# Two graph propagations, relational messages, an LSTM step and an MLP

A Trainium2 kernel in raw Bass, and a series of changes to it. Each change is traced through the code, then its result is given.

The kernel makes three passes over 391 tiles of 128 edges: indirect DMAs gather source rows into `rows`, TensorE multiplies each tile by a selection block in `sel` that VectorE builds, and VectorE adds the product into a 32-column window of `acc`. ScalarE copies each finished 128-node chunk of `acc` to `sums`, and with TensorE and VectorE completes it by a dense product, by normalisation and relation messages, or by an LSTM step and an MLP. Before the passes `x` is normalised in five groups and stored to `table[0]` through three buffers in `rows`. Semaphores counted across passes and loop trips give the order between engines and DMAs. `disorder` sums three tests of the edge order; the checked edges are ordered by destination and raise none of them, so it is 0 and every engine takes the `If` branch, while `Else` would scan all 25 chunks for each tile.

## The inputs

The reference program's inputs, by name, type and shape:

~~~text
x: float32 [3125, 256]
src: int32 [50000]
dst: int32 [50000]
edge_type_2: int32 [50000]
edge_weight: float32 [50000]
L0_gnn_W1: float32 [256, 256]
L0_gnn_W2: float32 [256, 256]
L1_gnn_W_rel: float32 [2, 256, 256]
L1_gnn_b_rel: float32 [2, 256]
L1_gnn_W_ih: float32 [1024, 256]
L1_gnn_b_ih: float32 [1024]
L1_gnn_b_hh: float32 [1024]
L1_gnn_W1: float32 [128, 256]
L1_gnn_b1: float32 [128]
L1_gnn_W2: float32 [128, 128]
L1_gnn_b2: float32 [128]
L1_gnn_W3: float32 [256, 128]
L1_gnn_b3: float32 [256]
~~~

## The kernel

This version passes the check below.

~~~python
from contextlib import ExitStack
import numpy as np
import concourse.bass as bass
from concourse import mybir
F32 = mybir.dt.float32
I32 = mybir.dt.int32
ALU = mybir.AluOpType
ACT = mybir.ActivationFunctionType
AX_X = mybir.AxisListType.X
P = 128
N_NODES = 3125
N_EDGES = 50000
D = 256
K = D // P
CHUNKS = -(-N_NODES // P)
NODES = CHUNKS * P
LAST_ROWS = N_NODES - (CHUNKS - 1) * P
TILES = -(-N_EDGES // P)
BLOCK = 8
BLOCKS = -(-TILES // BLOCK)
COLS = BLOCKS * BLOCK
ROUND = 2 * BLOCK
ROUNDS = TILES // ROUND
TAIL = TILES - ROUNDS * ROUND
SPAN = 32
MARGIN = BLOCK
BANKS = 4
PROPS = 3
REL = 2
HALF = D // 2
EPS = 1e-5
GROUPS = 5
GC = CHUNKS // GROUPS
PAD_REL = REL
def build(nc, x, src_t, dst_t, dst_seq, rel_t, weight_t, w_prop1, w_prop2, w_rel_t, b_rel_cols, b_rel_row,
          w_ih_t, b_ih_cols, b_hh_cols, w_mlp1, b_mlp1, w_mlp2, b_mlp2, w_mlp3, b_mlp3, out):
    with ExitStack() as ctx:
        def sb(name, shape, dt=F32):
            return ctx.enter_context(nc.sbuf_tensor(name, shape, dt))
        def bank(name):
            return ctx.enter_context(nc.psum_tensor(name, [P, 512], F32))
        def sem(name):
            return ctx.enter_context(nc.semaphore(name))
        table = [nc.dram_tensor("table_hidden", (NODES, D), F32, kind="Internal").ap(),
                 nc.dram_tensor("table_mid", (NODES, D), F32, kind="Internal").ap(),
                 nc.dram_tensor("table_messages", (REL * NODES, D), F32, kind="Internal").ap()]
        nodes = sb("nodes", [P, CHUNKS * D])
        acc = sb("acc", [P, K, NODES])
        rows = sb("rows", [P, ROUND, D])
        src_idx = sb("src_idx", [P, COLS], I32)
        msg_idx = sb("msg_idx", [P, COLS], I32)
        dst_i = sb("dst_i", [P, COLS], I32)
        rel_i = sb("rel_i", [P, COLS], I32)
        weight = sb("weight", [P, COLS])
        known = sb("known", [P, COLS])
        dst_f = sb("dst_f", [P, COLS])
        dst_off = sb("dst_off", [P, COLS])
        seq_i = sb("seq_i", [P, TILES + 1], I32)
        seq_f = sb("seq_f", [P, TILES + 1])
        steps = sb("steps", [P, TILES])
        idx_stage = sb("idx_stage", [P, ROUND], I32)
        sel = sb("sel", [P, ROUND, SPAN])
        sel_wide = sb("sel_wide", [P, P])
        iota_i = sb("iota_i", [P, NODES], I32)
        iota_f = sb("iota_f", [P, NODES])
        final_cols = sb("final_cols", [P, ROUNDS - 1])
        final_i = sb("final_i", [P, ROUNDS - 1], I32)
        zeros = sb("zeros", [P, K, P])
        ones = sb("ones", [P, P])
        identity = sb("identity", [P, P])
        eps = sb("eps", [P, 1])
        flags = sb("flags", [P, 4])
        flag_sum = sb("flag_sum", [P, 1])
        far = sb("far", [P, ROUNDS - 1])
        disorder = sb("disorder", [P, 1], I32)
        w_prop = [sb("w_prop1_sb", [P, K, D]), sb("w_prop2_sb", [P, K, D])]
        w_rel = sb("w_rel_sb", [P, REL, K, D])
        b_rel_c = sb("b_rel_c", [P, REL * K])
        b_rel_r = sb("b_rel_r", [1, REL * D])
        w_ih = sb("w_ih_sb", [P, K, 4 * D])
        b_ih = sb("b_ih_sb", [P, 4 * K])
        b_hh = sb("b_hh_sb", [P, 4 * K])
        b_gate = sb("b_gate", [P, 4 * K])
        w1 = sb("w1_sb", [P, K, HALF])
        b1 = sb("b1_sb", [HALF, 1])
        w2 = sb("w2_sb", [HALF, HALF])
        b2 = sb("b2_sb", [HALF, 1])
        w3 = sb("w3_sb", [HALF, D])
        b3 = sb("b3_sb", [1, D])
        sums = sb("sums", [P, K, P])
        out_rows = [sb("out_rows0", [P, REL, D]), sb("out_rows1", [P, REL, D])]
        bn = sb("bn", [P, CHUNKS, 6])
        mean_var = sb("mean_var", [P, CHUNKS, 2])
        std = sb("std", [P, CHUNKS])
        rstd = sb("rstd", [P, CHUNKS])
        shift = sb("shift", [P, CHUNKS])
        hidden = sb("hidden", [P, D])
        hidden_t = sb("hidden_t", [P, K, P])
        rel1_t = sb("rel1_t", [P, REL, K, P])
        gate_i = sb("gate_i", [P, K, P])
        gate_g = sb("gate_g", [P, K, P])
        gate_o = sb("gate_o", [P, K, P])
        cell = sb("cell", [P, K, P])
        cell_tanh = sb("cell_tanh", [P, K, P])
        lstm_t = sb("lstm_t", [P, K, P])
        mlp1_t = sb("mlp1_t", [HALF, P])
        mlp2_t = sb("mlp2_t", [HALF, P])
        tile_ps = [bank(f"tile_ps{i}") for i in range(BANKS)]
        iota_ps = bank("iota_ps")
        ps_a, ps_b, ps_c = bank("ps_a"), bank("ps_b"), bank("ps_c")
        iota_cols = iota_ps[:, 0:BLOCK * SPAN].rearrange("p (t n) -> p t n", n=SPAN)
        one_hot = iota_ps[:, BLOCK * SPAN:2 * BLOCK * SPAN].rearrange("p (t n) -> p t n", n=SPAN)
        edges_in, seq_in, weights_in = sem("edges_in"), sem("seq_in"), sem("weights_in")
        x_in = [sem(f"x_in{g}") for g in range(GROUPS)]
        iota_made, const_made, zero_made, identity_made = (
            sem("iota_made"), sem("const_made"), sem("zero_made"), sem("identity_made"))
        settled = sem("settled")
        iota_ready, bias_ready = sem("iota_ready"), sem("bias_ready")
        edge_step = sem("edge_step")
        starts_ready, flags_ready, disorder_summed, path_ready = (
            sem("starts_ready"), sem("flags_ready"), sem("disorder_summed"), sem("path_ready"))
        group_bn, group_stats, group_std, group_rstd, group_shift, group_hidden = (
            sem("group_bn"), sem("group_stats"), sem("group_std"), sem("group_rstd"), sem("group_shift"),
            sem("group_hidden"))
        hidden_stored = [sem(f"hidden_stored{g}") for g in range(GROUPS)]
        table_stored = [sem(f"table_stored{p}") for p in range(PROPS)]
        staged = [sem(f"staged{h}") for h in range(2)]
        gathered = [sem(f"gathered{s}") for s in range(ROUND)]
        hot_ready, sel_ready, product_done, added = (
            sem("hot_ready"), sem("sel_ready"), sem("product_done"), sem("added"))
        wide_staged, wide_gathered, wide_sel, wide_product, wide_added = (
            sem("wide_staged"), sem("wide_gathered"), sem("wide_sel"), sem("wide_product"), sem("wide_added"))
        sums_ready, acc_cleared, dense_done = sem("sums_ready"), sem("acc_cleared"), sem("dense_done")
        rows_ready = sem("rows_ready")
        x2_ready, bn_ready, stats_ready, std_ready, rstd_ready, shift_ready, hidden_ready = (
            sem("x2_ready"), sem("bn_ready"), sem("stats_ready"), sem("std_ready"), sem("rstd_ready"),
            sem("shift_ready"), sem("hidden_ready"))
        turned, turned_copied, rel1_done, rel1_ready, rel2_done = (
            sem("turned"), sem("turned_copied"), sem("rel1_done"), sem("rel1_ready"), sem("rel2_done"))
        gates_ready, cell_ready, cell_tanh_ready, lstm_ready = (
            sem("gates_ready"), sem("cell_ready"), sem("cell_tanh_ready"), sem("lstm_ready"))
        mlp1_done, mlp1_ready, mlp2_done, mlp2_ready, mlp3_done, y_ready, y_stored = (
            sem("mlp1_done"), sem("mlp1_ready"), sem("mlp2_done"), sem("mlp2_ready"), sem("mlp3_done"),
            sem("y_ready"), sem("y_stored"))
        WEIGHTS = 14
        def path(eng):
            eng.wait_ge(path_ready, 1)
            return nc.values_load(disorder[0:1, 0:1], engines=[eng.engine], min_val=0, max_val=1 << 20,
                                  skip_runtime_bounds_check_because="a count of flags, never negative")
        def settle(eng):
            eng.sem_inc(settled, 1)
        def chunk_cols(c):
            return acc[:, :, bass.ds(c * P, P)]
        def chunk_nodes(c):
            return nodes[:, bass.ds(c * D, D)]
        def pair(ps):
            return ps[:, 0:K * P].rearrange("p (k n) -> p k n", k=K)
        block = ctx.enter_context(nc.Block())
        @block.sync
        def _(sp):
            for to, of in ((dst_i, dst_t), (src_idx, src_t), (rel_i, rel_t), (weight, weight_t)):
                sp.dma_start(to[:, :], of).then_inc(edges_in, 16)
            sp.dma_start(seq_i[:, :], dst_seq).then_inc(seq_in, 16)
            for g in range(GROUPS):
                sp.dma_start(nodes[:, g * GC * D:(g + 1) * GC * D].rearrange("p (c f) -> p c f", f=D),
                             x.rearrange("(c p) f -> p c f", p=P)[:, g * GC:(g + 1) * GC, :]).then_inc(x_in[g], 16)
            for to, of in ((w_prop[0], w_prop1), (w_prop[1], w_prop2), (w_rel, w_rel_t), (b_rel_c, b_rel_cols),
                           (b_rel_r, b_rel_row), (w_ih, w_ih_t), (b_ih, b_ih_cols), (b_hh, b_hh_cols),
                           (w1, w_mlp1), (b1, b_mlp1), (w2, w_mlp2), (b2, b_mlp2), (w3, w_mlp3), (b3, b_mlp3)):
                sp.dma_start(to[:], of).then_inc(weights_in, 16)
            def stage(p, b, half):
                index = msg_idx if p == 2 else src_idx
                sp.dma_start(idx_stage[:, half * BLOCK:(half + 1) * BLOCK],
                             index[:, bass.ds(b * BLOCK, BLOCK)]).then_inc(staged[half], 16)
            sp.wait_ge(edges_in, 64)
            disordered = path(sp)
            with sp.If(disordered == 0):
                for p in range(PROPS):
                    if p > 0:
                        sp.wait_ge(product_done, TILES * p)
                    stage(p, 0, 0)
                    stage(p, 1, 1)
                    with sp.Fori(1, ROUNDS) as i:
                        sp.wait_ge(product_done, TILES * p + i * ROUND - BLOCK)
                        stage(p, 2 * i, 0)
                        sp.wait_ge(product_done, TILES * p + i * ROUND)
                        stage(p, 2 * i + 1, 1)
                    sp.wait_ge(product_done, TILES * p + ROUNDS * ROUND - BLOCK)
                    stage(p, BLOCKS - 1, 0)
            with sp.Else():
                for p in range(PROPS):
                    index = msg_idx if p == 2 else src_idx
                    with sp.Fori(0, TILES) as j:
                        sp.dma_start(idx_stage[:, 0:1], index[:, bass.ds(j, 1)]).then_inc(wide_staged, 16)
                        sp.wait_ge(wide_gathered, (j + (TILES * p + 1)) * 16)
                        settle(sp)
            sp.wait_ge(y_stored, 16 * CHUNKS)
        @block.gpsimd
        def _(pool):
            nc.gpsimd.iota(iota_i[:, :], pattern=[[1, NODES]], base=0, channel_multiplier=0).then_inc(iota_made, 1)
            nc.gpsimd.iota(final_i[:, :], pattern=[[P, ROUNDS - 1]], base=P, channel_multiplier=0)\
                .then_inc(iota_made, 1)
            nc.gpsimd.memset(ones[:, :], 1.0).then_inc(const_made, 1)
            nc.gpsimd.memset(eps[:, :], EPS).then_inc(const_made, 1)
            nc.gpsimd.memset(zeros[:], 0.0).then_inc(const_made, 1)
            nc.gpsimd.memset(identity[:, :], 0.0).then_inc(zero_made, 1)
            nc.gpsimd.memset(acc[:], 0.0).then_inc(const_made, 1)
            pool.wait_ge(zero_made, 1)
            nc.gpsimd.affine_select(out=identity[:, :], in_=identity[:, :], compare_op=ALU.not_equal, fill=1.0,
                                    base=0, pattern=[[-1, P]], channel_multiplier=1).then_inc(identity_made, 1)
            def table_complete(p):
                if p == 0:
                    for g in range(GROUPS):
                        pool.wait_ge(hidden_stored[g], 16)
                else:
                    pool.wait_ge(table_stored[p], 16 * CHUNKS)
            def gather(p, s, out_sem):
                pool.indirect_dma_start(rows[:, s, :], None, table[p][:, :],
                                        bass.IndirectOffsetOnAxis(ap=idx_stage[:, s:s + 1], axis=0))\
                    .then_inc(out_sem, 16)
            def round_(p, i, first, tiles):
                for s in range(tiles):
                    if s % BLOCK == 0:
                        half = s // BLOCK
                        uses = ROUNDS + (1 if half * BLOCK < TAIL else 0)
                        pool.wait_ge(staged[half], (i + (uses * p + 1)) * 16)
                    if s % 4 == 0 and not first:
                        pool.wait_ge(product_done, i * ROUND + (TILES * p - ROUND + min(s + 4, tiles)))
                        settle(pool)
                    gather(p, s, gathered[s])
            disordered = path(pool)
            with pool.If(disordered == 0):
                for p in range(PROPS):
                    table_complete(p)
                    round_(p, 0, True, ROUND)
                    with pool.Fori(1, ROUNDS) as i:
                        round_(p, i, False, ROUND)
                    round_(p, ROUNDS, False, TAIL)
            with pool.Else():
                for p in range(PROPS):
                    table_complete(p)
                    with pool.Fori(0, TILES) as j:
                        pool.wait_ge(wide_staged, (j + (TILES * p + 1)) * 16)
                        settle(pool)
                        gather(p, 0, wide_gathered)
                        pool.wait_ge(wide_product, (j + (TILES * p + 1)) * CHUNKS)
        @block.vector
        def _(dve):
            dve.wait_ge(edges_in, 64)
            nc.vector.tensor_copy(dst_f[:, :], dst_i[:, :]).then_inc(edge_step, 1)
            dve.wait_ge(iota_made, 2)
            nc.vector.tensor_copy(final_cols[:, :], final_i[:, :]).then_inc(edge_step, 1)
            nc.vector.tensor_copy(iota_f[:, :], iota_i[:, :]).then_inc(iota_ready, 1)
            for t in range(BLOCK):
                nc.vector.tensor_copy(iota_cols[:, t, :], iota_i[:, 0:SPAN]).then_inc(iota_ready, 1)
            nc.vector.tensor_scalar(msg_idx[:, :], rel_i[:, :], 1.0, float(NODES), ALU.is_equal, ALU.mult)\
                .then_inc(edge_step, 1)
            nc.vector.tensor_scalar(known[:, :], rel_i[:, :], 0.0, None, ALU.is_equal).then_inc(edge_step, 1)
            dve.wait_ge(edge_step, 4)
            nc.vector.tensor_tensor(msg_idx[:, :], msg_idx[:, :], src_idx[:, :], ALU.add).then_inc(edge_step, 1)
            nc.vector.scalar_tensor_tensor(out=known[:, :], in0=rel_i[:, :], scalar=1.0, in1=known[:, :],
                                           op0=ALU.is_equal, op1=ALU.add).then_inc(edge_step, 1)
            dve.wait_ge(starts_ready, 1)
            nc.vector.tensor_tensor(dst_off[:, :], dst_f[:, :], ps_a[:, 0:COLS], ALU.subtract).then_inc(edge_step, 1)
            nc.vector.tensor_tensor(far[:, :], ps_a[:, ROUND + MARGIN:COLS - MARGIN:ROUND], final_cols[:, :],
                                    ALU.is_lt).then_inc(edge_step, 1)
            dve.wait_ge(seq_in, 16)
            nc.vector.tensor_copy(seq_f[:, :], seq_i[:, :]).then_inc(edge_step, 1)
            dve.wait_ge(edge_step, 9)
            nc.vector.tensor_reduce(flags[:, 0:1], far[:, :], AX_X, ALU.add).then_inc(edge_step, 1)
            nc.vector.tensor_reduce(flags[:, 1:2], dst_off[:, 0:TILES], AX_X, ALU.max).then_inc(edge_step, 1)
            nc.vector.tensor_tensor(steps[:, :], seq_f[:, 1:TILES + 1], seq_f[:, 0:TILES], ALU.is_lt)\
                .then_inc(edge_step, 1)
            dve.wait_ge(edge_step, 12)
            nc.vector.tensor_scalar(flags[:, 1:2], flags[:, 1:2], float(SPAN - 1), None, ALU.is_gt)\
                .then_inc(edge_step, 1)
            nc.vector.tensor_reduce(flags[:, 2:3], steps[:, :], AX_X, ALU.add).then_inc(edge_step, 1)
            dve.wait_ge(edge_step, 14)
            nc.vector.tensor_reduce(flag_sum[:, :], flags[:, 0:3], AX_X, ALU.add).then_inc(flags_ready, 1)
            dve.wait_ge(disorder_summed, 1)
            nc.vector.tensor_copy(disorder[:, :], ps_b[:, 0:1]).then_inc(path_ready, 1)
            def group_scale(g):
                a, b = g * GC, (g + 1) * GC
                dve.wait_ge(group_std, g + 1)
                nc.vector.reciprocal(rstd[:, a:b], std[:, a:b]).then_inc(group_rstd, 1)
                dve.wait_ge(group_rstd, g + 1)
                nc.vector.scalar_tensor_tensor(out=shift[:, a:b], in0=mean_var[:, a:b, 0], scalar=-1.0,
                                               in1=rstd[:, a:b], op0=ALU.mult, op1=ALU.mult)\
                    .then_inc(group_shift, 1)
            for g in range(GROUPS):
                dve.wait_ge(x_in[g], 16)
                for c in range(g * GC, (g + 1) * GC):
                    nc.vector.bn_stats(bn[:, c, :], nodes[:, c * D:(c + 1) * D]).then_inc(group_bn, 1)
                dve.wait_ge(group_bn, (g + 1) * GC)
                for c in range(g * GC, (g + 1) * GC):
                    last = nc.vector.bn_aggr(mean_var[:, c, :], bn[:, c, :])
                last.then_inc(group_stats, 1)
                if g > 0:
                    group_scale(g - 1)
            group_scale(GROUPS - 1)
            def build_block(p, b, half):
                value = known if p == 2 else weight
                cols = bass.ds(b * BLOCK, BLOCK)
                if p > 0 or not isinstance(b, int) or b > 0:
                    dve.wait_ge(sel_ready, b + BLOCKS * p)
                nc.vector.tensor_tensor(one_hot, iota_cols,
                                        dst_off[:, cols].unsqueeze(2).to_broadcast([P, BLOCK, SPAN]),
                                        ALU.is_equal).then_inc(hot_ready, 1)
                dve.wait_ge(hot_ready, b + (BLOCKS * p + 1))
                nc.vector.tensor_tensor(sel[:, half * BLOCK:(half + 1) * BLOCK, :], one_hot,
                                        value[:, cols].unsqueeze(2).to_broadcast([P, BLOCK, SPAN]),
                                        ALU.mult).then_inc(sel_ready, 1)
            def first_destinations(b):
                _, starts = nc.values_load_multi_w_load_instructions(
                    dst_i[0:1, bass.ds(b * BLOCK, BLOCK)], engines=[dve.engine], min_val=0,
                    max_val=N_NODES - 1, skip_runtime_bounds_check_because="destinations are nodes")
                return starts
            def add_tile(p, i, s, start):
                dve.wait_ge(product_done, i * ROUND + (TILES * p + s + 1))
                if p > 0 or s > 0 or not isinstance(i, int) or i > 0:
                    dve.wait_ge(added, i * ROUND + (TILES * p + s))
                window = acc[:, :, bass.ds(start, SPAN)]
                nc.vector.tensor_tensor(window, tile_ps[s % BANKS][:, 0:K * SPAN].rearrange("p (k n) -> p k n", k=K),
                                        window, ALU.add).then_inc(added, 1)
            def residual(c):
                dve.wait_ge(dense_done, c + (CHUNKS + 1))
                nc.vector.tensor_tensor(chunk_nodes(c), ps_a[:, 0:D], chunk_nodes(c), ALU.add).then_inc(x2_ready, 1)
                dve.wait_ge(x2_ready, c + 1)
                settle(dve)
                nc.vector.bn_stats(bn[:, 0, :], chunk_nodes(c)).then_inc(bn_ready, 1)
                dve.wait_ge(bn_ready, c + 1)
                settle(dve)
                nc.vector.bn_aggr(mean_var[:, 0, :], bn[:, 0, :]).then_inc(stats_ready, 1)
            def norm_scale(c):
                dve.wait_ge(std_ready, c + 1)
                nc.vector.reciprocal(rstd[:, 0:1], std[:, 0:1]).then_inc(rstd_ready, 1)
                dve.wait_ge(rstd_ready, c + 1)
                nc.vector.scalar_tensor_tensor(out=shift[:, 0:1], in0=mean_var[:, 0, 0:1], scalar=-1.0,
                                               in1=rstd[:, 0:1], op0=ALU.mult, op1=ALU.mult)\
                    .then_inc(shift_ready, 1)
            def cell_state(c):
                dve.wait_ge(gates_ready, c + 1)
                nc.vector.tensor_tensor(cell[:], gate_i[:], gate_g[:], ALU.mult).then_inc(cell_ready, 1)
            def lstm_out(c):
                dve.wait_ge(cell_tanh_ready, c + 1)
                nc.vector.tensor_tensor(lstm_t[:], gate_o[:], cell_tanh[:], ALU.mult).then_inc(lstm_ready, 1)
            def result(c):
                dve.wait_ge(mlp3_done, c + 1)
                if isinstance(c, int) and c == CHUNKS - 1:
                    y = out_rows[1][:, 0, :]
                else:
                    y = out_rows[0][:, 0, :]
                    if not isinstance(c, int) or c > 0:
                        dve.wait_ge(y_stored, c * 16)
                nc.vector.tensor_tensor(y, ps_b[:, 0:D], chunk_nodes(c), ALU.add).then_inc(y_ready, 1)
            def chunk_step(p, c, s):
                if p == 1:
                    if s == 9:
                        residual(c)
                    if s == 10:
                        norm_scale(c)
                if p == 2:
                    if s == 10:
                        cell_state(c)
                    if s == 11:
                        lstm_out(c)
                    if s == 15:
                        result(c)
            def round_(p, i, chunk, tiles):
                for s in range(tiles):
                    if s == 0:
                        starts = first_destinations(2 * i)
                        if tiles == ROUND:
                            build_block(p, 2 * i + 1, 1)
                    if s == BLOCK:
                        starts = first_destinations(2 * i + 1)
                        build_block(p, 2 * i + 2, 0)
                    add_tile(p, i, s, starts[s % BLOCK])
                    if chunk is not None:
                        chunk_step(p, chunk, s)
            dve.wait_ge(weights_in, 16 * WEIGHTS)
            nc.vector.tensor_tensor(b_gate[:, :], b_ih[:, :], b_hh[:, :], ALU.add).then_inc(bias_ready, 1)
            dve.wait_ge(iota_ready, BLOCK + 1)
            dve.wait_ge(const_made, 4)
            disordered = path(dve)
            with dve.If(disordered == 0):
                for p in range(PROPS):
                    if p > 0:
                        dve.wait_ge(acc_cleared, CHUNKS * p)
                    build_block(p, 0, 0)
                    round_(p, 0, None, ROUND)
                    with dve.Fori(1, ROUNDS) as i:
                        round_(p, i, i - 1, ROUND)
                    round_(p, ROUNDS, None, TAIL)
                    for c in (CHUNKS - 2, CHUNKS - 1):
                        for s in range(ROUND):
                            chunk_step(p, c, s)
            with dve.Else():
                for p in range(PROPS):
                    value = known if p == 2 else weight
                    if p > 0:
                        dve.wait_ge(acc_cleared, CHUNKS * p)
                    with dve.Fori(0, TILES) as j:
                        with dve.Fori(0, CHUNKS) as w:
                            done = (j + TILES * p) * CHUNKS + w + 1
                            nc.vector.tensor_scalar(sel_wide[:, :], iota_f[:, bass.ds(w * P, P)],
                                                    dst_f[:, bass.ds(j, 1)], value[:, bass.ds(j, 1)],
                                                    ALU.is_equal, ALU.mult).then_inc(wide_sel, 1)
                            dve.wait_ge(wide_product, done)
                            nc.vector.tensor_tensor(chunk_cols(w), pair(tile_ps[0]), chunk_cols(w), ALU.add)\
                                .then_inc(wide_added, 1)
                            dve.wait_ge(wide_added, done)
                    if p > 0:
                        for s in range(ROUND):
                            chunk_step(p, 0, s)
                        with dve.Fori(1, CHUNKS - 1) as c:
                            for s in range(ROUND):
                                chunk_step(p, c, s)
                        for s in range(ROUND):
                            chunk_step(p, CHUNKS - 1, s)
        @block.scalar
        def _(act):
            act.wait_ge(const_made, 4)
            for g in range(GROUPS):
                a, b = g * GC, (g + 1) * GC
                act.wait_ge(group_stats, g + 1)
                nc.scalar.activation(std[:, a:b], mean_var[:, a:b, 1], ACT.Sqrt, bias=eps[:, 0:1])\
                    .then_inc(group_std, 1)
                act.wait_ge(group_shift, g + 1)
                buf = (g % 3) * GC
                if g >= 3:
                    act.wait_ge(hidden_stored[g - 3], 16)
                for c in range(a, b):
                    last = nc.scalar.activation(rows[:, buf + c - a, :], nodes[:, c * D:(c + 1) * D], ACT.Relu,
                                                bias=shift[:, c:c + 1], scale=rstd[:, c:c + 1])
                last.then_inc(group_hidden, 1)
                act.wait_ge(group_hidden, g + 1)
                act.dma_start(table[0].rearrange("(c p) f -> p c f", p=P)[:, a:b, :], rows[:, buf:buf + GC, :])\
                    .then_inc(hidden_stored[g], 16)
            act.wait_ge(weights_in, 16 * WEIGHTS)
            act.wait_ge(bias_ready, 1)
            def take_sums(p, c, n):
                nc.scalar.activation(sums[:], chunk_cols(c), ACT.Copy).then_inc(sums_ready, 1)
                if p < PROPS - 1:
                    act.wait_ge(sums_ready, n + 1)
                    settle(act)
                    nc.scalar.activation(chunk_cols(c), zeros[:], ACT.Copy).then_inc(acc_cleared, 1)
            def mid_rows(c, last):
                y = out_rows[last][:, 0, :]
                act.wait_ge(dense_done, c + 1)
                nc.scalar.activation(y, ps_a[:, 0:D], ACT.Copy).then_inc(rows_ready, 1)
                act.wait_ge(rows_ready, c + 1)
                act.dma_start(table[1][bass.ds(c * P, P), :], y).then_inc(table_stored[1], 16)
                if not last:
                    act.wait_ge(table_stored[1], (c + 1) * 16)
            def messages(c, last):
                act.wait_ge(stats_ready, c + 1)
                nc.scalar.activation(std[:, 0:1], mean_var[:, 0, 1:2], ACT.Sqrt, bias=eps[:, 0:1])\
                    .then_inc(std_ready, 1)
                act.wait_ge(shift_ready, c + 1)
                settle(act)
                nc.scalar.activation(hidden[:, :], chunk_nodes(c), ACT.Relu, bias=shift[:, 0:1],
                                     scale=rstd[:, 0:1]).then_inc(hidden_ready, 1)
                act.wait_ge(turned, c + 1)
                nc.scalar.activation(hidden_t[:], pair(ps_b), ACT.Copy).then_inc(turned_copied, 1)
                act.wait_ge(rel1_done, c + 1)
                for r in range(REL):
                    for m in range(K):
                        n = r * K + m
                        done = nc.scalar.activation(rel1_t[:, r, m, :], ps_c[:, n * P:(n + 1) * P], ACT.Relu,
                                                    bias=b_rel_c[:, n:n + 1])
                done.then_inc(rel1_ready, 1)
                y = out_rows[last]
                act.wait_ge(rel2_done, c + 1)
                nc.scalar.activation(y[:], ps_a[:, :].rearrange("p (r f) -> p r f", r=REL), ACT.Relu)\
                    .then_inc(rows_ready, 1)
                act.wait_ge(rows_ready, c + (CHUNKS + 1))
                act.dma_start(table[2].rearrange("(r n) f -> n r f", r=REL)[bass.ds(c * P, P), :, :], y[:])\
                    .then_inc(table_stored[2], 16)
                if not last:
                    act.wait_ge(table_stored[2], (c + 1) * 16)
            def lstm_mlp(c, last):
                act.wait_ge(dense_done, c + (2 * CHUNKS + 1))
                for ps, off, to, gate, func in ((ps_a, 0, gate_i, 0, ACT.Sigmoid), (ps_a, D, gate_g, 2, ACT.Tanh),
                                                (ps_b, D, gate_o, 3, ACT.Sigmoid)):
                    for m in range(K):
                        done = nc.scalar.activation(to[:, m, :], ps[:, off + m * P:off + (m + 1) * P], func,
                                                    bias=b_gate[:, gate * K + m:gate * K + m + 1])
                done.then_inc(gates_ready, 1)
                act.wait_ge(cell_ready, c + 1)
                nc.scalar.activation(cell_tanh[:], cell[:], ACT.Tanh).then_inc(cell_tanh_ready, 1)
                act.wait_ge(mlp1_done, c + 1)
                nc.scalar.activation(mlp1_t[:, :], ps_c[:, 0:P], ACT.Relu, bias=b1[:, 0:1]).then_inc(mlp1_ready, 1)
                act.wait_ge(mlp2_done, c + 1)
                nc.scalar.activation(mlp2_t[:, :], ps_c[:, P:2 * P], ACT.Relu, bias=b2[:, 0:1])\
                    .then_inc(mlp2_ready, 1)
                act.wait_ge(y_ready, c + 1)
                if last:
                    act.dma_start(out[(CHUNKS - 1) * P:N_NODES, :], out_rows[1][0:LAST_ROWS, 0, :])\
                        .then_inc(y_stored, 16)
                else:
                    act.dma_start(out[bass.ds(c * P, P), :], out_rows[0][:, 0, :]).then_inc(y_stored, 16)
            def chunk(p, c, last):
                take_sums(p, c, c + CHUNKS * p)
                (mid_rows, messages, lstm_mlp)[p](c, last)
            disordered = path(act)
            with act.If(disordered == 0):
                for p in range(PROPS):
                    with act.Fori(0, ROUNDS - 1) as c:
                        act.wait_ge(added, c * ROUND + (TILES * p + ROUND + MARGIN))
                        settle(act)
                        chunk(p, c, False)
                    act.wait_ge(added, TILES * (p + 1))
                    chunk(p, CHUNKS - 2, False)
                    chunk(p, CHUNKS - 1, True)
            with act.Else():
                for p in range(PROPS):
                    act.wait_ge(wide_added, TILES * CHUNKS * (p + 1))
                    with act.Fori(0, CHUNKS - 1) as c:
                        chunk(p, c, False)
                    chunk(p, CHUNKS - 1, True)
        @block.tensor
        def _(pe):
            pe.wait_ge(const_made, 4)
            pe.wait_ge(edge_step, 1)
            nc.tensor.matmul(ps_a[:, 0:COLS], ones[0:1, :], dst_f[0:1, :], start=True, stop=True)\
                .then_inc(starts_ready, 1)
            pe.wait_ge(flags_ready, 1)
            nc.tensor.matmul(ps_b[:, 0:1], ones[:, :], flag_sum[:, :], start=True, stop=True)\
                .then_inc(disorder_summed, 1)
            pe.wait_ge(identity_made, 1)
            pe.wait_ge(weights_in, 16 * WEIGHTS)
            def tile(p, i, s):
                j = i * ROUND + (TILES * p + s)
                if s % BLOCK == 0:
                    pe.wait_ge(sel_ready, 2 * i + (BLOCKS * p + s // BLOCK + 1))
                uses = ROUNDS + (1 if s < TAIL else 0)
                pe.wait_ge(gathered[s], (i + (uses * p + 1)) * 16)
                if p > 0 or s >= BANKS or not isinstance(i, int) or i > 0:
                    pe.wait_ge(added, j - (BANKS - 1))
                for k in range(K):
                    last = nc.tensor.matmul(tile_ps[s % BANKS][:, k * SPAN:(k + 1) * SPAN],
                                            rows[:, s, k * P:(k + 1) * P], sel[:, s, :], start=True, stop=True)
                last.then_inc(product_done, 1)
            def apply(c, p):
                pe.wait_ge(sums_ready, c + (CHUNKS * p + 1))
                for k in range(K):
                    last = nc.tensor.matmul(ps_a[:, 0:D], sums[:, k, :], w_prop[p][:, k, :], start=(k == 0),
                                            stop=(k == K - 1))
                last.then_inc(dense_done, 1)
            def turn(c):
                pe.wait_ge(hidden_ready, c + 1)
                for k in range(K):
                    last = nc.tensor.transpose(ps_b[:, k * P:(k + 1) * P], hidden[:, k * P:(k + 1) * P],
                                               identity[:, :])
                last.then_inc(turned, 1)
            def rel_first(c):
                pe.wait_ge(turned_copied, c + 1)
                for r in range(REL):
                    for m in range(K):
                        n = r * K + m
                        for k in range(K):
                            last = nc.tensor.matmul(ps_c[:, n * P:(n + 1) * P], w_rel[:, r, k, m * P:(m + 1) * P],
                                                    hidden_t[:, k, :], start=(k == 0), stop=(k == K - 1))
                last.then_inc(rel1_done, 1)
            def rel_second(c):
                pe.wait_ge(rel1_ready, c + 1)
                for r in range(REL):
                    cols = ps_a[:, r * D:(r + 1) * D]
                    for k in range(K):
                        nc.tensor.matmul(cols, rel1_t[:, r, k, :], w_rel[:, r, k, :], start=(k == 0), stop=False)
                    last = nc.tensor.matmul(cols, ones[0:1, :], b_rel_r[0:1, r * D:(r + 1) * D], start=False,
                                            stop=True)
                last.then_inc(rel2_done, 1)
            def gates(c):
                pe.wait_ge(sums_ready, c + (2 * CHUNKS + 1))
                for ps, off, gate in ((ps_a, 0, 0), (ps_a, D, 2), (ps_b, D, 3)):
                    for m in range(K):
                        col = gate * D + m * P
                        for k in range(K):
                            last = nc.tensor.matmul(ps[:, off + m * P:off + (m + 1) * P], w_ih[:, k, col:col + P],
                                                    sums[:, k, :], start=(k == 0), stop=(k == K - 1))
                last.then_inc(dense_done, 1)
            def mlp_first(c):
                pe.wait_ge(lstm_ready, c + 1)
                for k in range(K):
                    last = nc.tensor.matmul(ps_c[:, 0:P], w1[:, k, :], lstm_t[:, k, :], start=(k == 0),
                                            stop=(k == K - 1))
                last.then_inc(mlp1_done, 1)
            def mlp_second(c):
                pe.wait_ge(mlp1_ready, c + 1)
                nc.tensor.matmul(ps_c[:, P:2 * P], w2[:, :], mlp1_t[:, :], start=True, stop=True)\
                    .then_inc(mlp2_done, 1)
            def mlp_third(c):
                pe.wait_ge(mlp2_ready, c + 1)
                nc.tensor.matmul(ps_b[:, 0:D], mlp2_t[:, :], w3[:, :], start=True, stop=False)
                nc.tensor.matmul(ps_b[:, 0:D], ones[0:1, :], b3[0:1, :], start=False, stop=True)\
                    .then_inc(mlp3_done, 1)
            def chunk_step(p, c, s):
                if p < 2 and s == 8:
                    apply(c, p)
                if p == 1:
                    if s == 12:
                        turn(c)
                    if s == 13:
                        rel_first(c)
                    if s == 15:
                        rel_second(c)
                if p == 2:
                    if s == 8:
                        gates(c)
                    if s == 12:
                        mlp_first(c)
                    if s == 13:
                        mlp_second(c)
                    if s == 14:
                        mlp_third(c)
            def round_(p, i, chunk, tiles):
                for s in range(tiles):
                    tile(p, i, s)
                    if chunk is not None:
                        chunk_step(p, chunk, s)
            disordered = path(pe)
            with pe.If(disordered == 0):
                for p in range(PROPS):
                    round_(p, 0, None, ROUND)
                    with pe.Fori(1, ROUNDS) as i:
                        round_(p, i, i - 1, ROUND)
                    round_(p, ROUNDS, None, TAIL)
                    for c in (CHUNKS - 2, CHUNKS - 1):
                        for s in range(ROUND):
                            chunk_step(p, c, s)
            with pe.Else():
                for p in range(PROPS):
                    with pe.Fori(0, TILES) as j:
                        pe.wait_ge(wide_gathered, (j + (TILES * p + 1)) * 16)
                        settle(pe)
                        with pe.Fori(0, CHUNKS) as w:
                            pe.wait_ge(wide_sel, (j + TILES * p) * CHUNKS + w + 1)
                            for k in range(K):
                                last = nc.tensor.matmul(tile_ps[0][:, k * P:(k + 1) * P],
                                                        rows[:, 0, k * P:(k + 1) * P], sel_wide[:, :],
                                                        start=True, stop=True)
                            last.then_inc(wide_product, 1)
                    with pe.Fori(0, CHUNKS) as c:
                        for s in range(ROUND):
                            chunk_step(p, c, s)
def kernel(x, src, dst, edge_type_2, edge_weight, L0_gnn_W1, L0_gnn_W2, L1_gnn_W_rel, L1_gnn_b_rel, L1_gnn_W_ih,
           L1_gnn_b_ih, L1_gnn_b_hh, L1_gnn_W1, L1_gnn_b1, L1_gnn_W2, L1_gnn_b2, L1_gnn_W3, L1_gnn_b3):
    import concourse.bacc as bacc
    from concourse.bass_utils import run_bass_kernel_spmd
    def tiled(a, fill):
        a = np.asarray(a)
        return np.ascontiguousarray(
            np.concatenate([a, np.full(COLS * P - N_EDGES, fill, a.dtype)]).reshape(COLS, P).T)
    def halves(a):
        return np.ascontiguousarray(a.reshape(K, P, a.shape[1]).transpose(1, 0, 2))
    def cols(a):
        return np.ascontiguousarray(np.asarray(a).reshape(-1, P).T)
    x = np.asarray(x)
    dst = np.asarray(dst)
    w_rel = np.asarray(L1_gnn_W_rel)
    in_order = np.concatenate([dst, np.full(TILES * (P + 1) - N_EDGES, N_NODES - 1, dst.dtype)])
    arrays = {
        "x": np.concatenate([x, np.zeros((NODES - N_NODES, D), x.dtype)]),
        "src_t": tiled(src, 0),
        "dst_t": tiled(dst, N_NODES - 1),
        "dst_seq": np.ascontiguousarray(np.concatenate(
            [in_order[:P * TILES].reshape(P, TILES), in_order[TILES:].reshape(P, TILES)[:, 0:1]], axis=1)),
        "rel_t": tiled(edge_type_2, PAD_REL),
        "weight_t": tiled(edge_weight, 0),
        "w_prop1": halves(np.asarray(L0_gnn_W1)),
        "w_prop2": halves(np.asarray(L0_gnn_W2)),
        "w_rel_t": np.ascontiguousarray(w_rel.transpose(0, 2, 1).reshape(REL, K, P, D).transpose(2, 0, 1, 3)),
        "b_rel_cols": cols(L1_gnn_b_rel),
        "b_rel_row": np.asarray(L1_gnn_b_rel).reshape(1, REL * D),
        "w_ih_t": halves(np.ascontiguousarray(np.asarray(L1_gnn_W_ih).T)),
        "b_ih_cols": cols(L1_gnn_b_ih),
        "b_hh_cols": cols(L1_gnn_b_hh),
        "w_mlp1": halves(np.ascontiguousarray(np.asarray(L1_gnn_W1).T)),
        "b_mlp1": cols(L1_gnn_b1),
        "w_mlp2": np.ascontiguousarray(np.asarray(L1_gnn_W2).T),
        "b_mlp2": cols(L1_gnn_b2),
        "w_mlp3": np.ascontiguousarray(np.asarray(L1_gnn_W3).T),
        "b_mlp3": np.asarray(L1_gnn_b3).reshape(1, D),
    }
    nc = bacc.Bacc("TRN2", target_bir_lowering=False, num_devices=1)
    args = [nc.dram_tensor(name, a.shape, mybir.dt.from_np(a.dtype), kind="ExternalInput").ap()
            for name, a in arrays.items()]
    out = nc.dram_tensor("out", (N_NODES, D), F32, kind="ExternalOutput").ap()
    build(nc, *args, out)
    return run_bass_kernel_spmd(nc, [arrays], core_ids=[0]).results[0]["out"]
~~~

## The check

Each version is built for the chip and then run in the instruction-level simulator with its race detector on. The run must end, and the outputs must be finite and agree with the reference within bounds. A version can fail by a data race (a PSUM bank conflict among them), a semaphore race, a deadlock, NaN or inf, wrong values, a read of memory that it has not written, or a refusal by the build. The simulator fills memory that was never written with NaN and refuses most reads of bytes that still belong to an earlier tile.

## Change 1, to the kernel above

~~~diff
--- before.py
+++ after.py
@@ -23,6 +23,7 @@
 ROUNDS = TILES // ROUND
 TAIL = TILES - ROUNDS * ROUND
 SPAN = 32
+SIDE = P // SPAN
 MARGIN = BLOCK
 BANKS = 4
 PROPS = 3
@@ -320,8 +321,9 @@
                 if p > 0 or s > 0 or not isinstance(i, int) or i > 0:
                     dve.wait_ge(added, i * ROUND + (TILES * p + s))
                 window = acc[:, :, bass.ds(start, SPAN)]
-                nc.vector.tensor_tensor(window, tile_ps[s % BANKS][:, 0:K * SPAN].rearrange("p (k n) -> p k n", k=K),
-                                        window, ALU.add).then_inc(added, 1)
+                own = (s % SIDE) * SPAN
+                nc.vector.tensor_tensor(window, pair(tile_ps[s % BANKS])[:, :, own:own + SPAN], window, ALU.add)\
+                    .then_inc(added, 1)
             def residual(c):
                 dve.wait_ge(dense_done, c + (CHUNKS + 1))
                 nc.vector.tensor_tensor(chunk_nodes(c), ps_a[:, 0:D], chunk_nodes(c), ALU.add).then_inc(x2_ready, 1)
@@ -538,9 +540,10 @@
                 pe.wait_ge(gathered[s], (i + (uses * p + 1)) * 16)
                 if p > 0 or s >= BANKS or not isinstance(i, int) or i > 0:
                     pe.wait_ge(added, j - (BANKS - 1))
+                side = s - s % SIDE
                 for k in range(K):
-                    last = nc.tensor.matmul(tile_ps[s % BANKS][:, k * SPAN:(k + 1) * SPAN],
-                                            rows[:, s, k * P:(k + 1) * P], sel[:, s, :], start=True, stop=True)
+                    last = nc.tensor.matmul(tile_ps[s % BANKS][:, k * P:(k + 1) * P], rows[:, s, k * P:(k + 1) * P],
+                                            sel[:, side:side + SIDE, :], start=True, stop=True)
                 last.then_inc(product_done, 1)
             def apply(c, p):
                 pe.wait_ge(sums_ready, c + (CHUNKS * p + 1))
~~~

The change has each tile's matmuls multiply by the `sel` columns of four neighbouring tiles, filling `P` bank columns per half, and has `add_tile` add only the `SPAN` columns at `own`. Two things are to be checked: whether all four slices in `sel[:, side:side + SIDE, :]` are built and unchanging while the matmuls read them, and whether `own` selects tile `s`'s product in both halves of its bank.

`build_block` writes all eight slices of a half with one multiply and raises `sel_ready`. With `s` from 0 to 15, `side` is 0, 4, 8 or 12, so the four slices stay inside slices 0–7 or 8–15, and the `sel_ready` wait at `s % BLOCK == 0` covers them. In the tail, tiles 4 to 6 read slices 4 to 7; block 48 runs to column 391 of `COLS` = 392, so slice 7 is written too. VectorE rebuilds a half after `add_tile` has waited for `product_done` of that half's last tile, and TensorE's matmuls complete in program order, as "TensorE: Matmul & The Clock Gate" in the Trainium skill states. The slices are complete and steady.

The matmul for half `k` fills bank columns `k * P` to `k * P + 127`. Tile `s` is slice `s - side` = `s % SIDE` of the four, at offset `(s % SIDE) * SPAN`, which is `own`. `pair` splits columns 0 to 255 into halves of 128, so `own:own + SPAN` takes tile `s`'s 32 columns in each half.

Verdict: it passes the check.

Result: the version passed the check.

## Change 2, to the kernel above

~~~diff
--- before.py
+++ after.py
@@ -148,7 +148,7 @@
             return nc.values_load(disorder[0:1, 0:1], engines=[eng.engine], min_val=0, max_val=1 << 20,
                                   skip_runtime_bounds_check_because="a count of flags, never negative")
         def settle(eng):
-            eng.sem_inc(settled, 1)
+            eng.wait_ge(path_ready, 1)
         def chunk_cols(c):
             return acc[:, :, bass.ds(c * P, P)]
         def chunk_nodes(c):
~~~

The change makes `settle` a wait for `path_ready` to reach 1, where it was an increment of `settled`. Two things are to be checked: whether the register-valued waits ahead of each `settle` call still hold back the instructions after it, and whether every engine that calls `settle` can pass the new wait with nothing depending on the count in `settled`.

Every call of `settle` follows a `wait_ge` in the same engine's stream, such as the `product_done` wait before `gather`, or `act.wait_ge(sums_ready, n + 1)` before `chunk_cols(c)` is cleared. Those waits keep their semaphores and values. The stream now has two waits in a row, and the instruction behind them needs both: the matmuls that read slots `s` to `s + 3` of `rows` are done before gathers refill them, the copy into `sums` is done before the clear, and `x2_ready` is reached before `bn_stats`. Each register-valued wait still holds its instruction.

`path_ready` is raised once, to 1, by the `tensor_copy` into `disorder`, and nothing lowers it. All calls of `settle` run inside the `If` and `Else` bodies, which each engine enters after `path(eng)`, whose first line is `eng.wait_ge(path_ready, 1)`. The new wait is met on arrival on all five engines. `settled` is named only where it is made and in the old `settle`, so no wait depended on its count.

Verdict: it passes the check.

Result: the version passed the check.

## Change 3, to the kernel above

~~~diff
--- before.py
+++ after.py
@@ -122,9 +122,8 @@
         group_bn, group_stats, group_std, group_rstd, group_shift, group_hidden = (
             sem("group_bn"), sem("group_stats"), sem("group_std"), sem("group_rstd"), sem("group_shift"),
             sem("group_hidden"))
-        hidden_stored = [sem(f"hidden_stored{g}") for g in range(GROUPS)]
         table_stored = [sem(f"table_stored{p}") for p in range(PROPS)]
-        staged = [sem(f"staged{h}") for h in range(2)]
+        staged = sem("staged")
         gathered = [sem(f"gathered{s}") for s in range(ROUND)]
         hot_ready, sel_ready, product_done, added = (
             sem("hot_ready"), sem("sel_ready"), sem("product_done"), sem("added"))
@@ -171,7 +170,7 @@
             def stage(p, b, half):
                 index = msg_idx if p == 2 else src_idx
                 sp.dma_start(idx_stage[:, half * BLOCK:(half + 1) * BLOCK],
-                             index[:, bass.ds(b * BLOCK, BLOCK)]).then_inc(staged[half], 16)
+                             index[:, bass.ds(b * BLOCK, BLOCK)]).then_inc(staged, 16)
             sp.wait_ge(edges_in, 64)
             disordered = path(sp)
             with sp.If(disordered == 0):
@@ -208,12 +207,6 @@
             pool.wait_ge(zero_made, 1)
             nc.gpsimd.affine_select(out=identity[:, :], in_=identity[:, :], compare_op=ALU.not_equal, fill=1.0,
                                     base=0, pattern=[[-1, P]], channel_multiplier=1).then_inc(identity_made, 1)
-            def table_complete(p):
-                if p == 0:
-                    for g in range(GROUPS):
-                        pool.wait_ge(hidden_stored[g], 16)
-                else:
-                    pool.wait_ge(table_stored[p], 16 * CHUNKS)
             def gather(p, s, out_sem):
                 pool.indirect_dma_start(rows[:, s, :], None, table[p][:, :],
                                         bass.IndirectOffsetOnAxis(ap=idx_stage[:, s:s + 1], axis=0))\
@@ -221,9 +214,7 @@
             def round_(p, i, first, tiles):
                 for s in range(tiles):
                     if s % BLOCK == 0:
-                        half = s // BLOCK
-                        uses = ROUNDS + (1 if half * BLOCK < TAIL else 0)
-                        pool.wait_ge(staged[half], (i + (uses * p + 1)) * 16)
+                        pool.wait_ge(staged, (2 * i + (BLOCKS * p + s // BLOCK + 1)) * 16)
                     if s % 4 == 0 and not first:
                         pool.wait_ge(product_done, i * ROUND + (TILES * p - ROUND + min(s + 4, tiles)))
                         settle(pool)
@@ -231,14 +222,14 @@
             disordered = path(pool)
             with pool.If(disordered == 0):
                 for p in range(PROPS):
-                    table_complete(p)
+                    pool.wait_ge(table_stored[p], 16 * (GROUPS if p == 0 else CHUNKS))
                     round_(p, 0, True, ROUND)
                     with pool.Fori(1, ROUNDS) as i:
                         round_(p, i, False, ROUND)
                     round_(p, ROUNDS, False, TAIL)
             with pool.Else():
                 for p in range(PROPS):
-                    table_complete(p)
+                    pool.wait_ge(table_stored[p], 16 * (GROUPS if p == 0 else CHUNKS))
                     with pool.Fori(0, TILES) as j:
                         pool.wait_ge(wide_staged, (j + (TILES * p + 1)) * 16)
                         settle(pool)
@@ -301,8 +292,6 @@
             def build_block(p, b, half):
                 value = known if p == 2 else weight
                 cols = bass.ds(b * BLOCK, BLOCK)
-                if p > 0 or not isinstance(b, int) or b > 0:
-                    dve.wait_ge(sel_ready, b + BLOCKS * p)
                 nc.vector.tensor_tensor(one_hot, iota_cols,
                                         dst_off[:, cols].unsqueeze(2).to_broadcast([P, BLOCK, SPAN]),
                                         ALU.is_equal).then_inc(hot_ready, 1)
@@ -429,14 +418,14 @@
                 act.wait_ge(group_shift, g + 1)
                 buf = (g % 3) * GC
                 if g >= 3:
-                    act.wait_ge(hidden_stored[g - 3], 16)
+                    act.wait_ge(table_stored[0], 16 * (g - 2))
                 for c in range(a, b):
                     last = nc.scalar.activation(rows[:, buf + c - a, :], nodes[:, c * D:(c + 1) * D], ACT.Relu,
                                                 bias=shift[:, c:c + 1], scale=rstd[:, c:c + 1])
                 last.then_inc(group_hidden, 1)
                 act.wait_ge(group_hidden, g + 1)
                 act.dma_start(table[0].rearrange("(c p) f -> p c f", p=P)[:, a:b, :], rows[:, buf:buf + GC, :])\
-                    .then_inc(hidden_stored[g], 16)
+                    .then_inc(table_stored[0], 16)
             act.wait_ge(weights_in, 16 * WEIGHTS)
             act.wait_ge(bias_ready, 1)
             def take_sums(p, c, n):
~~~

The change merges the two `staged` semaphores into one, counts the hidden stores on `table_stored[0]` in place of `hidden_stored`, and drops the `sel_ready` wait from `build_block`. Two things are to be checked: whether each count awaited on `staged` and `table_stored[0]` proves that the DMAs it stands for have landed, and whether `one_hot` is rewritten only after the previous block's multiply has read it.

On ScalarE the store of group `g` adds 16 to `table_stored[0]`, and stores 0, 1 and 2 are issued with no wait on one another. At `g` = 3 the wait asks for `16 * (g - 2)` = 16, while those three can bring 48. "DMA: Bandwidth & Descriptors" in the Trainium skill says that a DMA's 16 increments come from engines finishing independently, and that a later DMA can fill an earlier one's count. The wait can pass while store 0 still reads `rows[:, 0:5, :]`, which group 3's activations then overwrite.

`staged` has the same fault: `stage(0, 0, 0)` and `stage(0, 1, 1)` fly together against a wait for 16. In gpsimd's stream that wait follows `16 * GROUPS` = 80, which needs stores 3 and 4, issued after ScalarE's wait at `g` = 3. So ScalarE's is met first.

`one_hot` is read by one block's multiply and rewritten by the next compare, both on VectorE, whose queue is strict FIFO: they start in that order, but this does not show that the multiply has finished reading. The count of 16 on `table_stored[0]` does not prove that store 0 is finished.

Verdict: it fails with a semaphore race.

Result: the version failed with a semaphore race.

~~~text
SemaphoreRace: Activation (I-2613) waits for semaphore $126 table_stored0 >= 16, which can be met by Activation (I-2588) (incremented it to 16) and also by Activation (I-2608) (incremented it to 48): on hardware the wait may pass after either.
~~~

## Change 4, to the kernel above

This one passes the check and is taken as given; a later change starts from it.

~~~diff
--- before.py
+++ after.py
@@ -443,7 +443,6 @@
                 nc.scalar.activation(sums[:], chunk_cols(c), ACT.Copy).then_inc(sums_ready, 1)
                 if p < PROPS - 1:
                     act.wait_ge(sums_ready, n + 1)
-                    settle(act)
                     nc.scalar.activation(chunk_cols(c), zeros[:], ACT.Copy).then_inc(acc_cleared, 1)
             def mid_rows(c, last):
                 y = out_rows[last][:, 0, :]
@@ -458,7 +457,6 @@
                 nc.scalar.activation(std[:, 0:1], mean_var[:, 0, 1:2], ACT.Sqrt, bias=eps[:, 0:1])\
                     .then_inc(std_ready, 1)
                 act.wait_ge(shift_ready, c + 1)
-                settle(act)
                 nc.scalar.activation(hidden[:, :], chunk_nodes(c), ACT.Relu, bias=shift[:, 0:1],
                                      scale=rstd[:, 0:1]).then_inc(hidden_ready, 1)
                 act.wait_ge(turned, c + 1)
~~~

## Change 5, on top of change 4

~~~diff
--- before.py
+++ after.py
@@ -429,14 +429,14 @@
                 act.wait_ge(group_shift, g + 1)
                 buf = (g % 3) * GC
                 if g >= 3:
-                    act.wait_ge(hidden_stored[g - 3], 16)
+                    act.wait_ge(table_stored[0], 16 * (g - 2))
                 for c in range(a, b):
                     last = nc.scalar.activation(rows[:, buf + c - a, :], nodes[:, c * D:(c + 1) * D], ACT.Relu,
                                                 bias=shift[:, c:c + 1], scale=rstd[:, c:c + 1])
                 last.then_inc(group_hidden, 1)
                 act.wait_ge(group_hidden, g + 1)
                 act.dma_start(table[0].rearrange("(c p) f -> p c f", p=P)[:, a:b, :], rows[:, buf:buf + GC, :])\
-                    .then_inc(hidden_stored[g], 16)
+                    .then_inc(table_stored[0], 16)
             act.wait_ge(weights_in, 16 * WEIGHTS)
             act.wait_ge(bias_ready, 1)
             def take_sums(p, c, n):
@@ -457,6 +457,7 @@
                 nc.scalar.activation(std[:, 0:1], mean_var[:, 0, 1:2], ACT.Sqrt, bias=eps[:, 0:1])\
                     .then_inc(std_ready, 1)
                 act.wait_ge(shift_ready, c + 1)
+                settle(act)
                 nc.scalar.activation(hidden[:, :], chunk_nodes(c), ACT.Relu, bias=shift[:, 0:1],
                                      scale=rstd[:, 0:1]).then_inc(hidden_ready, 1)
                 act.wait_ge(turned, c + 1)
~~~

The change has the scalar engine count its stores into `table[0]` on `table_stored[0]` in place of `hidden_stored`, and puts back the `settle` call in `messages`. Two things are to be checked: whether `16 * (g - 2)` on `table_stored[0]` proves that the store of group `g - 3` has finished with its part of `rows`, and whether every semaphore that `table_complete` waits on is raised.

Store `g` leaves buffer `(g % 3) * GC` with `.then_inc(table_stored[0], 16)`. When ScalarE comes to `g` = 3, stores 0, 1 and 2 have been issued with no wait on any of them, worth 48 in all, and the wait asks for `16 * (g - 2)` = 16. By "DMA: Bandwidth & Descriptors" in the Trainium skill, each DMA's increments come singly from engines that finish independently, and DMAs sharing a semaphore can fill a count between them. So 16 can be made up of stores 1 and 2 while store 0 still reads `rows[:, 0:5, :]`, and group 3's activations write there. The count does not prove that store `g - 3` is finished.

`table_complete(0)` waits for 16 on each of the five `hidden_stored`, and the store was the only line that raised them, so gpsimd would stop there. That second fault does not hold back ScalarE, whose prologue needs `const_made`, which gpsimd raises before that point, and VectorE's `group_stats` and `group_shift`; it reaches the ambiguous wait before everything stands still. The restored `settle` merely raises `settled`.

Verdict: it fails with a semaphore race.

Result: the version failed with a semaphore race.

~~~text
SemaphoreRace: Activation (I-2629) waits for semaphore $131 table_stored0 >= 16, which can be met by Activation (I-2604) (incremented it to 16) and also by Activation (I-2624) (incremented it to 48): on hardware the wait may pass after either.
~~~

## Change 6, on top of change 1

~~~diff
--- before.py
+++ after.py
@@ -321,9 +321,8 @@
                 if p > 0 or s > 0 or not isinstance(i, int) or i > 0:
                     dve.wait_ge(added, i * ROUND + (TILES * p + s))
                 window = acc[:, :, bass.ds(start, SPAN)]
-                own = (s % SIDE) * SPAN
-                nc.vector.tensor_tensor(window, pair(tile_ps[s % BANKS])[:, :, own:own + SPAN], window, ALU.add)\
-                    .then_inc(added, 1)
+                nc.vector.tensor_tensor(window, tile_ps[s % BANKS][:, 0:K * SPAN].rearrange("p (k n) -> p k n", k=K),
+                                        window, ALU.add).then_inc(added, 1)
             def residual(c):
                 dve.wait_ge(dense_done, c + (CHUNKS + 1))
                 nc.vector.tensor_tensor(chunk_nodes(c), ps_a[:, 0:D], chunk_nodes(c), ALU.add).then_inc(x2_ready, 1)
~~~

The change has `add_tile` read the first `K * SPAN` columns of the tile's bank again, in place of the `SPAN` columns at `own` in each half, and leaves the matmuls in `tile` as they are. Two things are to be checked: whether a bank in `tile_ps` is overwritten only after `added` covers its last read, and whether the columns read hold tile `s`'s own product for both halves.

`tile` waits for `added` at `j - (BANKS - 1)` before it writes bank `s % BANKS`. That count covers the adds through tile `j - 4`, the bank's previous user within a pass. At the start of a later pass TensorE's `sel_ready` wait needs `build_block(p, 0, 0)`, which follows VectorE's wait for `CHUNKS * p` on `acc_cleared`, and ScalarE clears the last chunks only after all 391 adds of a pass. No bank is overwritten early.

The matmul for half `k` still fills columns `k * 128` to `k * 128 + 127` with four slices of 32, and tile `s`'s own slice begins at `(s % SIDE) * SPAN` inside them. `add_tile` now takes columns 0–31 as half 0 and 32–63 as half 1. Both lie in half 0's product, as slices `side` and `side + 1`. Half 1 of `acc` thus receives features 0–127 in place of 128–255 on every tile. Half 0 is right only where `s % 4` is 0; elsewhere tile `s`'s rows are weighted by another tile's selection. `acc` ends up finite and wrong.

Verdict: it gives wrong values.

Result: the version gave wrong values.

~~~text
output 0 (3125, 256): relative error 1.039e+00 (under 2e-2 is asked for); farthest at (145, 137): -92.7900161743164 for 349.9823913574219
~~~
